# A change to a kernel

A Trainium2 kernel in raw Bass. Each change is traced through the code before it is run; then its result is given, and at the end why.

## The inputs

From the reference program:

~~~python
kernel_name = 'mk_flamingo_gated_d2_seqx_r4_58bd3a'
~~~

The reference program's inputs, by name, type and shape:

~~~text
x: float32 [8, 100, 512]
ctx_2048: float32 [8, 361, 512]
g_xattn: float32 [2]
g_ffn: float32 [2]
L0_xattn_wq: float32 [512, 2048]
L0_xattn_wk: float32 [512, 512]
L0_xattn_wv: float32 [512, 512]
L0_xattn_wo: float32 [2048, 512]
L0_xattn_wk_ctx: float32 [512, 512]
L0_xattn_wv_ctx: float32 [512, 512]
L0_xattn_q_norm_w: float32 [128]
L0_xattn_k_norm_w: float32 [128]
L0_ffn_w_fc: float32 [1280, 512]
L0_ffn_w_proj: float32 [512, 1280]
L1_xattn_Wq: float32 [512, 512]
L1_xattn_bq: float32 [512]
L1_xattn_Wkv: float32 [512, 1024]
L1_xattn_bkv: float32 [1024]
L1_xattn_Wp: float32 [512, 512]
L1_xattn_bp: float32 [512]
L1_ffn_gate_w: float32 [16, 512]
L1_ffn_w1: float32 [16, 512, 352]
L1_ffn_w2: float32 [16, 352, 512]
L1_ffn_sw1: float32 [1, 512, 352]
L1_ffn_sw2: float32 [1, 352, 512]
~~~

## The kernel

This version passes the check below. Parts that the changes do not touch are left out, as marked.

~~~python
from contextlib import ExitStack
import concourse.bass as bass
from concourse import mybir
F32 = mybir.dt.float32
BF16 = mybir.dt.bfloat16
ALU = mybir.AluOpType
ACT = mybir.ActivationFunctionType
AX = mybir.AxisListType.X
NB, T, D = 8, 100, 512
SC = 361
KC = D // 128
CROWS = (128, 128, 105)
NC = len(CROWS)
COFF = (0, 128, 256)
HQ, HKV, HD = 16, 4, 128
# ... lines 16 to 24 left out
H1, D1 = 16, 32
# ... lines 26 to 37 left out
def layer0_attention(nc, env, x, ctxT, wq, wk, wv, wo, wkc, wvc, qw, kw, cos, sin, gates):
    X, ident, gate = env["X"], env["ident"], env["gate"]
    with ExitStack() as ctx:
        def sb(name, shape, dt=F32):
            return ctx.enter_context(nc.sbuf_tensor("a_" + name, shape, dt))
        def ps(name, shape, dt=F32):
            return ctx.enter_context(nc.psum_tensor("a_" + name, shape, dt))
        def sem(name):
            return ctx.enter_context(nc.semaphore("a_" + name))
# ... lines 47 to 70 left out
        identb, mask = sb("identb", [T, T], BF16), sb("mask", [T, T], BF16)
        mx, nm = sb("mx", [T, HQ]), sb("nm", [T, HQ])
        den, rden = sb("den", [T, HQ]), sb("rden", [T, HQ])
# ... lines 74 to 77 left out
        pS = [ps(f"pS{i}", [128, 512]) for i in range(2)]
        pT = [ps(f"pT{i}", [128, 512]) for i in range(2)]
# ... lines 80 to 93 left out
        s_full, nm_ready = sem("s_full"), sem("nm_ready")
# ... lines 95 to 128 left out
        def _(pe):
            def piece(u, j, first=False):
# ... lines 131 to 152 left out
                else:
                    k = j - (K0 if j < VS else V0)
                    pe.wait_ge(ctx_in, 16 * (u + 1))
                    n, lhs = CROWS[k], [ctx_sb[:, c, COFF[k]:COFF[k] + CROWS[k]] for c in range(KC)]
# ... lines 157 to 167 left out
            def turns_and_values(b):
                pe.wait_ge(piece_dve, DVEP * b + KS)
                for g in range(HKV):
                    pe.wait_ge(turn_free, TURNS * b + g + 1)
                    for r in range(REP):
                        h = REP * g + r
                        mm = nc.tensor.transpose(pT[g % 2][:, r * T:(r + 1) * T], qr[:, h * HD:(h + 1) * HD],
# ... lines 175 to 179 left out
                for g in range(HKV):
                    pe.wait_ge(turn_free, TURNS * b + 4 + g + 1)
                    for c in range(4):
                        n = ROWS0[c]
                        mm = nc.tensor.transpose(pT[g % 2][:, OFF0[c]:OFF0[c] + n], kr[0:n, c, g * HD:(g + 1) * HD],
                                                 ident[0:n, 0:n])
                    mm.then_inc(turn_full, 1)
            def scores(b, h):
                pe.wait_ge(exp_done, HQ * b + h + 1)
                if h == 0:
                    pe.wait_ge(turn_free, 2 + TURNS * b + 8)
                nc.tensor.matmul(pS[h % 2][0:T, 0:KEYS0], qT[:, h, :], kT[:, h // REP, :], start=True, stop=False)
                nc.tensor.matmul(pS[h % 2][0:T, SC:KEYS0], identb[:], mask[:], start=False, stop=True)\
                    .then_inc(s_full, 1)
            def turn_probs(b, h):
                pe.wait_ge(p_ready, HQ * b + h + 1)
                pe.wait_ge(turn_free, TURNS * b + 8 + h + 1)
                for c in range(4):
                    n = ROWS0[c]
                    mm = nc.tensor.transpose(pT[h % 2][0:n, c * T:(c + 1) * T], P[:, h % 3, OFF0[c]:OFF0[c] + n],
                                             ident[0:T, 0:T])
                mm.then_inc(turn_full, 1)
            def values(b, g):
                pe.wait_ge(turn_free, 2 + TURNS * b + 8 + REP * (g + 1))
                pe.wait_ge(piece_act, ACTP * b + ACTP)
                pe.wait_ge(av_done, HKV * b + g + 1)
                for c in range(4):
                    n = ROWS0[c]
                    mm = nc.tensor.matmul(pV[:, 0:REP * T], v_sb[0:n, c, g * HD:(g + 1) * HD], PTs[0:n, g % 2, c, :],
                                          start=(c == 0), stop=(c == 3))
                mm.then_inc(pv_full, 1)
# ... lines 211 to 219 left out
            def batch(b, more):
                turns_and_values(b)
                for i in range(HQ + 5):
                    if i < HQ:
                        scores(b, i)
                    if more and i in SLOT:
                        piece(b + 1, SLOT[i])
                    if 2 <= i < HQ + 2:
                        turn_probs(b, i - 2)
                    if i >= 6 and (i - 6) % REP == 0:
                        values(b, (i - 6) // REP)
                    if i >= 8 and (i - 8) % REP == 0:
                        project_out(b, (i - 8) // REP)
            pe.sem_inc(pv_full, 2)
# ... lines 234 to 241 left out
        def _(act):
# ... lines 243 to 249 left out
            def batch(b, more):
                for g in range(HKV):
                    act.wait_ge(turn_full, TURNS * b + g + 1)
                    nc.scalar.copy(qT[:, REP * g:REP * (g + 1), :],
                                   pT[g % 2][:, 0:REP * T].rearrange("p (r t) -> p r t", r=REP)).then_inc(turn_free, 1)
# ... lines 255 to 257 left out
                for j in range(VS, VS + 4):
# ... lines 259 to 261 left out
                    nc.scalar.copy(v_sb[0:n, c, :], pR[j % 2][0:n, :]).then_inc(piece_act, 1)
                for g in range(HKV):
                    act.wait_ge(turn_full, TURNS * b + 4 + g + 1)
                    nc.scalar.copy(kT[:, g, :], pT[g % 2][:, 0:KEYS0]).then_inc(turn_free, 1)
                for i in range(HQ + 2):
                    if i < HQ:
                        act.wait_ge(nm_ready, HQ * b + i + 1)
                        nc.scalar.activation(P[:, i % 3, :], pS[i % 2][0:T, 0:KEYS0], ACT.Exp, bias=nm[:, i:i + 1],
                                             scale=qscale[:, i:i + 1], accum_out=den[:, i:i + 1]).then_inc(exp_done, 1)
                    if more and SLOT.get(i, XT) != XT:
                        squares(b + 1, SLOT[i])
                    if i >= 2:
# ... lines 274 to 277 left out
                        nc.scalar.copy(PTs[:, h // REP % 2, :, h % REP * T:(h % REP + 1) * T],
                                       pT[h % 2][:, 0:4 * T].rearrange("p (c t) -> p c t", c=4)).then_inc(turn_free, 1)
            act.sem_inc(turn_free, 2)
            act.sem_inc(exp_done, 2)
# ... lines 282 to 291 left out
        def _(dve):
            def normalise(b):
                nc.vector.tensor_scalar(xn[:], X[0:T, b, :], mv[:, b, 0:1], rstd[:, b, :], ALU.subtract, ALU.mult)\
                    .then_inc(xn_ready, 1)
            def rotate(dst, j, c_ap, s_ap):
# ... lines 297 to 299 left out
                nc.vector.tensor_tensor(a, p, c_ap[:].unsqueeze(1).to_broadcast([T, REP, HD]), ALU.mult)
                nc.vector.tensor_tensor(b_[:, :, 0:hf], p[:, :, hf:HD],
                                        s_ap[:, 0:hf].unsqueeze(1).to_broadcast([T, REP, hf]), ALU.mult)
                nc.vector.tensor_tensor(b_[:, :, hf:HD], p[:, :, 0:hf],
                                        s_ap[:, hf:HD].unsqueeze(1).to_broadcast([T, REP, hf]), ALU.mult)
                dve.drain()
                nc.vector.tensor_tensor(dst, t1[:], t2[:], ALU.add).then_inc(piece_dve, 1)
                dve.drain()
            def piece(u, j):
# ... lines 309 to 316 left out
                if j < KS:
                    nc.vector.tensor_reduce(qss[:, REP * (j - 1):REP * j], s, AX, ALU.add)
# ... lines 319 to 321 left out
                nc.vector.tensor_reduce(kss[0:n, HKV * c:HKV * (c + 1)], s, AX, ALU.add)
# ... lines 323 to 325 left out
                nc.vector.tensor_tensor(kr[0:n, c, :].rearrange("p (h d) -> p h d", d=HD),
                                        pR[j % 2][0:n, :].rearrange("p (h d) -> p h d", d=HD),
                                        kw_sb[0:n, :].unsqueeze(1).to_broadcast([n, HKV, HD]), ALU.mult)\
                    .then_inc(piece_dve, 1)
            def batch(b, more):
                dve.wait_ge(sqrt_done, b + 1)
                nc.vector.reciprocal(kscale[:], ksr[:])
                nc.vector.reciprocal(qscale[:], qsr[:])
                dve.drain()
                nc.vector.tensor_scalar(qscale[:], qscale[:], float(HD) ** 0.5, None, ALU.mult)
                for c in range(4):
                    n = ROWS0[c]
                    k3 = kr[0:n, c, :].rearrange("p (h d) -> p h d", d=HD)
                    mm = nc.vector.tensor_tensor(k3, k3, kscale[0:n, HKV * c:HKV * (c + 1)].unsqueeze(2)
                                                 .to_broadcast([n, HKV, HD]), ALU.mult)
                mm.then_inc(k_scaled, 1)
                dve.drain()
                nc.vector.tensor_scalar(nqscale[:], qscale[:], -1.0, None, ALU.mult)
                if more:
                    normalise(b + 1)
                dve.drain()
                for i in range(HQ + 5):
                    if i < HQ:
                        dve.wait_ge(s_full, HQ * b + i + 1)
                        nc.vector.tensor_reduce(mx[:, i:i + 1], pS[i % 2][0:T, 0:KEYS0], AX, ALU.max)
                        dve.drain()
                        nc.vector.tensor_tensor(nm[:, i:i + 1], mx[:, i:i + 1], nqscale[:, i:i + 1], ALU.mult)\
                            .then_inc(nm_ready, 1)
                    if 1 <= i <= HQ:
                        h = i - 1
                        dve.wait_ge(exp_done, 2 + HQ * b + h + 1)
                        nc.vector.reciprocal(rden[:, h:h + 1], den[:, h:h + 1])
                        dve.drain()
                        nc.vector.tensor_scalar(P[:, h % 3, :], P[:, h % 3, :], rden[:, h:h + 1], None, ALU.mult)\
                            .then_inc(p_ready, 1)
                    if more and i in SLOT:
# ... lines 362 to 372 left out
                nc.vector.scalar_tensor_tensor(X[0:T, b, :], pY[0:T, :], gate[0:T, 0:1], X[0:T, b, :],
                                               ALU.mult, ALU.add).then_inc(y_done, 1)
            dve.sem_inc(av_done, 1)
            dve.sem_inc(y_done, 1)
# ... lines 377 to 379 left out
            nc.vector.memset(pT[0][:], 0.0)
            nc.vector.memset(pT[1][:], 0.0)
            dve.wait_ge(small_in, 80)
            dve.drain()
            dve.sem_inc(gate_ready, 1)
            hf = HD // 2
            for w, c_ap, s_ap in ((qw_sb, qcos, qsin), (kw_sb, kcos, ksin)):
                nc.vector.tensor_tensor(c_ap[:], cos_sb[:], w[0:T, :], ALU.mult)
                nc.vector.tensor_tensor(s_ap[:, 0:hf], sin_sb[:, 0:hf], w[0:T, hf:HD], ALU.mult)
                nc.vector.tensor_tensor(s_ap[:, hf:HD], sin_sb[:, hf:HD], w[0:T, 0:hf], ALU.mult)
# ... lines 390 to 395 left out
            dve.sem_inc(var_ready, 1)
            dve.wait_ge(std_ready, 1)
            nc.vector.reciprocal(rstd[:], std[:])
# ... lines 399 to 406 left out
def layer0_ffn(nc, env, w_fcT, w_projT):
    X, ident, gate = env["X"], env["ident"], env["gate"]
    N = HALF * T
    with ExitStack() as ctx:
        def sb(name, shape, dt=F32):
            return ctx.enter_context(nc.sbuf_tensor("b_" + name, shape, dt))
        def ps(name, shape, dt=F32):
            return ctx.enter_context(nc.psum_tensor("b_" + name, shape, dt))
        def sem(name):
            return ctx.enter_context(nc.semaphore("b_" + name))
# ... lines 417 to 443 left out
        o_done = sem("o_done")
# ... lines 445 to 451 left out
        def _(pe):
# ... lines 453 to 465 left out
            with pe.Fori(0, 2) as f:
# ... lines 467 to 477 left out
                for j in range(HALF):
                    pe.wait_ge(o_done, HALF * f + j + 1)
# ... lines 480 to 487 left out
        def _(act):
            act.sem_inc(relu_ready, 2)
            act.wait_ge(var_ready, 1)
            nc.scalar.activation(std[:], mv[:, :, 1:2], ACT.Sqrt, bias=eps[:]).then_inc(std_ready, 1)
            def high(b):
                act.wait_ge(x_full, b + 1)
                nc.scalar.copy(xp[:, 0, :, b * T:(b + 1) * T], pX[b % 2][:, 0:KC * T].rearrange("p (c t) -> p c t", c=KC))\
                    .then_inc(xhi_ready, 1)
            def middle(b):
                act.wait_ge(xrest_ready, b + 1)
                nc.scalar.copy(xp[:, 1, :, b * T:(b + 1) * T], xrest[:, b % 2, :].rearrange("p (c t) -> p c t", c=KC))\
# ... lines 499 to 504 left out
            for i, w in enumerate((wf, wp)):
# ... lines 506 to 508 left out
                nc.scalar.activation(absw[:], w[:], ACT.Abs, accum_out=rowsum[:, i:i + 1]).then_inc(abs_done, 1)
            with act.Fori(0, 2) as f:
                for m in range(FC + 2):
# ... lines 512 to 515 left out
                    if 1 <= m <= FC:
                        act.wait_ge(sq_ready, 2 + FC * f + m)
                        nc.scalar.copy(hp[:, 0, m - 1, :], hid[:, (m - 1) % 2, :]).then_inc(hi_ready, 1)
                    if m >= 2:
                        act.wait_ge(rest_ready, 2 + FC * f + m - 1)
                        nc.scalar.copy(hp[:, 1, m - 2, :], rest[:, (m - 2) % 2, :]).then_inc(mid_ready, 1)
        @block.vector
        def _(dve):
            dve.sem_inc(o_done, 2)
# ... lines 525 to 531 left out
            dve.sem_inc(var_ready, 1)
            dve.wait_ge(std_ready, 1)
            nc.vector.reciprocal(rstd[:], std[:])
            dve.drain()
            def normalise(b):
                if b >= 2:
                    dve.wait_ge(x_full, b - 1)
                nc.vector.tensor_scalar(xn[:, b % 2, :], X[0:T, b, :], mv[:, b, 0:1], rstd[:, b, :],
                                        ALU.subtract, ALU.mult).then_inc(xn_ready, 1)
# ... lines 541 to 560 left out
            nc.vector.tensor_scalar(mean[:], pM[:, 0:2], 1.0 / (FH * D), 1e-5, ALU.mult, ALU.max)
            dve.drain()
            nc.vector.tensor_scalar(thr[:], mean[:], 0.7, None, ALU.mult)
            nc.vector.tensor_scalar(nthr[:], mean[:], -0.7, None, ALU.mult)
            nc.vector.tensor_tensor(scale[:], mean[:, 0:1], mean[:, 0:1], ALU.mult)
            dve.drain()
            nc.vector.tensor_tensor(scale[:], scale[:], mean[:, 1:2], ALU.mult)
            dve.drain()
            nc.vector.tensor_tensor(scale[:], scale[:], gate[:, 2:3], ALU.mult)
# ... lines 570 to 576 left out
            dve.sem_inc(sq_ready, 2)
            dve.sem_inc(rest_ready, 2)
            dve.sem_inc(lo_ready, 2)
            with dve.Fori(0, 2) as f:
                for m in range(FC + 2):
                    if m < FC:
                        dve.wait_ge(relu_ready, 2 + FC * f + m + 1)
                        dve.wait_ge(rest_ready, FC * f + m + 1)
                        nc.vector.tensor_tensor(hid[:, m % 2, :], relu[:, m % 2, :], relu[:, m % 2, :], ALU.mult)\
# ... lines 586 to 597 left out
                for j in range(HALF):
                    dve.wait_ge(o_full, HALF * f + j + 1)
                    nc.vector.scalar_tensor_tensor(X[0:T, HALF * f + j, :], pO[j % 2][0:T, :], scale[0:T, :],
                                                   X[0:T, HALF * f + j, :], ALU.mult, ALU.add).then_inc(o_done, 1)
def fake_quant_steps(nc, dve, absmax, step, inv, group_scale=1.0):
    nc.vector.tensor_scalar(step, absmax, group_scale / 127.0, 1e-8, ALU.mult, ALU.max)
    dve.drain()
    nc.vector.reciprocal(inv, step)
    dve.drain()
    if group_scale != 1.0:
        nc.vector.tensor_scalar(inv, inv, group_scale, None, ALU.mult)
        dve.drain()
def layer1_context(nc, env, ctxT, Wkv, bkv):
    X, mv, rstd = env["X"], env["mv"], env["rstd"]
    K3T, V, vstep = env["K3T"], env["V"], env["vstep"]
    NCH = NB * NC
    with ExitStack() as ctx:
        def sb(name, shape, dt=F32):
            return ctx.enter_context(nc.sbuf_tensor("c_" + name, shape, dt))
        def ps(name, shape, dt=F32):
            return ctx.enter_context(nc.psum_tensor("c_" + name, shape, dt))
        def sem(name):
            return ctx.enter_context(nc.semaphore("c_" + name))
        scratch = env["scratch"]
        wkv = scratch[:, 0:KC * 1024].rearrange("p (c n) -> p c n", c=KC)
        ctx_sb = [scratch[:, KC * (1024 + i * SC):KC * (1024 + (i + 1) * SC)].rearrange("p (c n) -> p c n", c=KC)
# ... lines 624 to 628 left out
        amax, step, inv = sb("amax", [128, H1]), sb("step", [128, H1]), sb("inv", [128, H1])
        k3 = sb("k3", [128, 2, H1, 3 * D1], BF16)
        vmax, vall, vinv = sb("vmax", [128, D]), sb("vall", [128, D]), sb("vinv", [128, D])
        stats, std, eps = sb("stats", [T, 6]), sb("std", [T, NB, 1]), sb("eps", [T, 1])
        identb = env["identb"]
        pK = [ps(f"pK{i}", [128, 512]) for i in range(2)]
        pV = [ps(f"pV{i}", [128, 512]) for i in range(2)]
        pT = [[ps(f"pT{i}{j}", [128, 512]) for j in range(2)] for i in range(2)]
# ... lines 637 to 648 left out
        BODY = 2 * NC
        @block.sync
        def _(sp):
# ... lines 652 to 655 left out
            with sp.Fori(1, NB // 2) as w:
                for i in range(2):
                    sp.wait_ge(kv_full, BODY * w - BODY + NC * (i + 1))
                    sp.dma_start(ctx_sb[i], ctxT[2 * w + i]).then_inc(ctx_in[i], 16)
        @block.gpsimd
        def _(pool):
            nc.gpsimd.memset(identb[:], 0.0)
            pool.drain()
            nc.gpsimd.affine_select(out=identb[:], in_=identb[:], compare_op=ALU.not_equal, fill=1.0, base=0,
# ... lines 665 to 668 left out
        def _(pe):
            def turn(w, k):
                n = CROWS[k % NC]
                pe.wait_ge(lo_ready, 1 + BODY * w + k + 1)
                pe.wait_ge(copied, 2 * (BODY * w + k) + 2)
                for j in range(2):
                    out = pT[k % 2][j][:].bitcast(BF16)
                    for r in range(8):
                        mm = nc.tensor.transpose(out[0:96, r * 128:r * 128 + n], k3[0:n, k % 2, 8 * j + r, :],
                                                 identb[0:n, 0:n])
                mm.then_inc(turned, 1)
            pe.sem_inc(turned, 2)
            pe.wait_ge(w_in, 16)
            pe.wait_ge(ident_ready, 1)
            with pe.Fori(0, NB // 2) as w:
                for k in range(BODY):
                    i, c = k // NC, k % NC
# ... lines 686 to 689 left out
                    for half, out in ((0, pK[k % 2]), (1, pV[k % 2])):
                        for d in range(KC):
                            mm = nc.tensor.matmul(out[0:n, :], ctx_sb[i][:, d, COFF[c]:COFF[c] + n],
# ... lines 693 to 698 left out
        def _(act):
            act.sem_inc(copied, 4)
            act.wait_ge(var_ready, 1)
            nc.scalar.activation(std[:], mv[:, :, 1:2], ACT.Sqrt, bias=eps[:]).then_inc(std_ready, 1)
            with act.Fori(0, NB // 2) as w:
                for k in range(BODY + 1):
                    if k < BODY:
                        n = CROWS[k % NC]
                        act.wait_ge(kq_ready, BODY * w + k + 1)
                        act.wait_ge(turned, BODY * w + k + 1)
                        nc.scalar.copy(k3[0:n, k % 2, :, 0:D1], kq[0:n, :].rearrange("p (h d) -> p h d", d=D1))\
# ... lines 710 to 712 left out
                        nc.scalar.activation(absv[0:n, :], Vf[0:n, 2 * NC * w + k, :], ACT.Abs).then_inc(abs_ready, 1)
                        act.wait_ge(rest_ready, BODY * w + k + 1)
                        nc.scalar.copy(k3[0:n, k % 2, :, D1:2 * D1], rest[0:n, :].rearrange("p (h d) -> p h d", d=D1))\
                            .then_inc(mid_ready, 1)
                    if k >= 1:
                        q = k - 1
                        n = CROWS[q % NC]
                        act.wait_ge(turned, 2 + BODY * w + q + 1)
                        at = 2 * SC * w + SC * (q // NC) + COFF[q % NC]
                        for j in range(2):
                            nc.scalar.copy(K3T[:, 8 * j:8 * j + 8, bass.ds(at, n)],
                                           pT[q % 2][j][:].bitcast(BF16).rearrange("p (r t) -> p r t", t=128)[0:96, :, 0:n])\
                                .then_inc(copied, 1)
        @block.vector
        def _(dve):
            dve.sem_inc(kv_read, 2)
            dve.sem_inc(lo_ready, 1)
# ... lines 730 to 738 left out
            dve.sem_inc(var_ready, 1)
            dve.wait_ge(std_ready, 1)
            nc.vector.reciprocal(rstd[:], std[:])
            with dve.Fori(0, NB // 2) as w:
                for k in range(BODY):
                    i, c = k // NC, k % NC
                    n = CROWS[c]
                    heads = lambda t: t[0:n, :].rearrange("p (h d) -> p h d", d=D1)
                    wide = lambda t: t[0:n, :].unsqueeze(2).to_broadcast([n, H1, D1])
                    dve.wait_ge(kv_full, BODY * w + k + 1)
                    nc.vector.tensor_tensor(kb[0:n, :], pK[k % 2][0:n, :], bias[0:n, 0:D], ALU.add)
                    dve.drain()
                    nc.vector.tensor_reduce(amax[0:n, :], heads(kb), AX, ALU.max, apply_absolute_value=True)
                    dve.drain()
                    fake_quant_steps(nc, dve, amax[0:n, :], step[0:n, :], inv[0:n, :])
                    nc.vector.tensor_tensor(heads(kb), heads(kb), wide(inv), ALU.mult)
                    dve.drain()
                    nc.vector.tensor_scalar(kb[0:n, :], kb[0:n, :], MAGIC, -MAGIC, ALU.add, ALU.add)
                    dve.drain()
                    nc.vector.tensor_tensor(heads(kq), heads(kb), wide(step), ALU.mult).then_inc(kq_ready, 1)
                    ch = 2 * NC * w + NC * i + c
                    nc.vector.tensor_tensor(Vf[0:n, ch, :], pV[k % 2][0:n, :], bias[0:n, D:2 * D], ALU.add)\
# ... lines 761 to 763 left out
                    nc.vector.tensor_tensor(heads(rest), heads(kq), k3[0:n, k % 2, :, 0:D1], ALU.subtract)\
# ... lines 765 to 769 left out
                    nc.vector.tensor_tensor(k3[0:n, k % 2, :, 2 * D1:3 * D1], heads(rest), k3[0:n, k % 2, :, D1:2 * D1],
                                            ALU.subtract).then_inc(lo_ready, 1)
            dve.drain()
            dve.sem_inc(vmax_ready, 1)
            dve.wait_ge(vall_ready, 1)
            fake_quant_steps(nc, dve, vall[:], vstep[:], vinv[:])
            with dve.Fori(0, NB) as b:
                for c in range(NC):
                    n = CROWS[c]
                    v = Vf[0:n, NC * b + c, :]
                    nc.vector.tensor_tensor(v, v, vinv[0:n, :], ALU.mult)
                    dve.drain()
                    nc.vector.tensor_scalar(V[0:n, NC * b + c, :], v, MAGIC, -MAGIC, ALU.add, ALU.add)
def layer1_attention(nc, env, Wq, bq, Wp, bp):
    X, gate, ident, identb, mv, rstd = (env[k] for k in ("X", "gate", "ident", "identb", "mv", "rstd"))
    K3T, V, vstep = env["K3T"], env["V"], env["vstep"]
    HK = KEYS1 // 2
    LN255 = 5.541263545158426
    SCALE = float(D1) ** -0.5
    NCH, G = NB * NC, 8
    with ExitStack() as ctx:
        def sb(name, shape, dt=F32):
            return ctx.enter_context(nc.sbuf_tensor("d_" + name, shape, dt))
        def ps(name, shape, dt=F32):
            return ctx.enter_context(nc.psum_tensor("d_" + name, shape, dt))
        def sem(name):
            return ctx.enter_context(nc.semaphore("d_" + name))
        wq, wp = sb("wq", [128, KC, D]), sb("wp", [128, KC, D])
        bq_sb, bp_sb = sb("bq", [T, D]), sb("bp", [T, D])
        xn, xnT = sb("xn", [T, D]), sb("xnT", [128, KC, T])
        qb = sb("qb", [T, D])
        amax, qinv = sb("amax", [T, H1]), sb("qinv", [T, H1])
# ... lines 802 to 808 stand in the diff
        IT = sb("IT", [128, 2, NCH, T], BF16)
        O, OT, y = sb("O", [T, D]), sb("OT", [128, KC, T]), sb("y", [T, D])
        pS = [ps("pA", [128, 1536]), ps("pB", [128, 1536])]
        pT = [ps(f"pT{i}", [128, 512]) for i in range(2)]
        w_in, bias_in = sem("w_in"), sem("bias_in")
        xn_ready, xnT_ready, q3_ready, q_ready = sem("xn_s"), sem("xnT_s"), sem("q3_s"), sem("q_s")
        s_full = [sem("sA_full"), sem("sB_full")]
        e_done = [sem("eA_done"), sem("eB_done")]
        nm_ready = sem("nm_ready")
# ... lines 818 to 840 stand in the diff
        assert len(order(True)) % 2 == 0
        def full(eng, at, base, name):
            bank, k = at[name]
            eng.wait_ge(t_full[bank], base + k + 1)
            return bank
        @block.sync
        def _(sp):
            sp.dma_start(wq[:], Wq.rearrange("(c p) n -> p c n", p=128)).then_inc(w_in, 16)
            sp.dma_start(bq_sb[:], bq.partition_broadcast(T)).then_inc(bias_in, 16)
            sp.dma_start(bp_sb[:], bp.partition_broadcast(T)).then_inc(bias_in, 16)
            sp.dma_start(wp[:], Wp.rearrange("(c p) n -> p c n", p=128)).then_inc(w_in, 16)
        @block.tensor
        def _(pe):
            def take(at, base, name):
                bank, k = at[name]
                pe.wait_ge(t_free[bank], base + k + 1)
                return bank
            def turn_x(at, base, t):
                bank = take(at, base, "x")
                pe.wait_ge(xn_ready, t + 1)
                for c in range(KC):
                    mm = nc.tensor.transpose(pT[bank][:, c * T:(c + 1) * T], xn[:, c * 128:(c + 1) * 128], ident[0:T, 0:T])
                mm.then_inc(t_full[bank], 1)
            def project_q(at, base, t):
                bank = take(at, base, "q")
                pe.wait_ge(xnT_ready, t + 1)
                for c in range(KC):
                    mm = nc.tensor.matmul(pT[bank][0:T, :], xnT[:, c, :], wq[:, c, :], start=(c == 0), stop=(c == KC - 1))
                mm.then_inc(t_full[bank], 1)
            def turn_q(at, base, t):
                pe.wait_ge(q3_ready, t + 1)
                for j, name in enumerate(("q3a", "q3b")):
                    bank = take(at, base, name)
                    out = pT[bank][:].bitcast(BF16)
                    for r in range(8):
# ... lines 876 to 901 stand in the diff
                bank = take(at, base, ("v", h))
                for ch in range(NCH):
                    n = CROWS[ch % NC]
# ... lines 905 to 912 stand in the diff
                mm.then_inc(t_full[bank], 1)
                bank = take(at, base, "y")
                pe.wait_ge(OT_ready, t + 1)
                for c in range(KC):
                    mm = nc.tensor.matmul(pT[bank][0:T, :], OT[:, c, :], wp[:, c, :], start=(c == 0), stop=(c == KC - 1))
# ... lines 918 to 944 stand in the diff
        @block.scalar
        def _(act):
            def copy_x(at, base, t):
                bank = full(act, at, base, "x")
                nc.scalar.copy(xnT[:], pT[bank][:, 0:KC * T].rearrange("p (c t) -> p c t", c=KC)).then_inc(t_free[bank], 1)
# ... lines 950 to 956 stand in the diff
                                   pT[bank][:].bitcast(BF16)[0:96, 0:8 * T].rearrange("p (r t) -> p r t", t=T))\
# ... lines 958 to 989 stand in the diff
                act.sem_inc(OT_ready, 1)
            for s in range(2):
                act.sem_inc(e_done[s], 1)
                act.sem_inc(t_free[s], 1)
# ... lines 994 to 1000 stand in the diff
        @block.vector
        def _(dve):
            heads = lambda t_: t_[:].rearrange("p (h d) -> p h d", d=D1)
            def normalise(t):
                nc.vector.tensor_scalar(xn[:], X[0:T, t, :], mv[:, t, 0:1], rstd[:, t, :], ALU.subtract, ALU.mult)\
                    .then_inc(xn_ready, 1)
            def quantise_q(at, base, t):
                bank = full(dve, at, base, "q")
                nc.vector.tensor_tensor(qb[:], pT[bank][0:T, :], bq_sb[:], ALU.add).then_inc(t_free[bank], 1)
                dve.drain()
                nc.vector.tensor_reduce(amax[:], heads(qb), AX, ALU.max, apply_absolute_value=True)
                dve.drain()
                fake_quant_steps(nc, dve, amax[:], qnew[:], qinv[:], SCALE)
                nc.vector.tensor_tensor(heads(qb), heads(qb), qinv[:].unsqueeze(2).to_broadcast([T, H1, D1]), ALU.mult)
                dve.drain()
                nc.vector.tensor_scalar(q3[:], heads(qb).unsqueeze(2).to_broadcast([T, H1, 3, D1]), MAGIC, -MAGIC,
                                        ALU.add, ALU.add).then_inc(q3_ready, 1)
            def steps(t):
                nc.vector.tensor_copy(qstep[:], qnew[:])
                nc.vector.tensor_scalar(nqstep[:], qnew[:], -1.0, None, ALU.mult)
                dve.drain()
            def maxima(t, h):
                for s in range(2):
                    dve.wait_ge(s_full[s], H1 * t + h + 1)
                    nc.vector.tensor_reduce(mx[:, 2 * (h % 2) + s:2 * (h % 2) + s + 1], pS[s][0:T, 0:HK], AX, ALU.max)
                dve.drain()
                a, b_ = mx[:, 2 * (h % 2):2 * (h % 2) + 1], mx[:, 2 * (h % 2) + 1:2 * (h % 2) + 2]
                nc.vector.tensor_tensor(a, a, b_, ALU.max)
                dve.drain()
                nc.vector.tensor_scalar(nm[:, h % 2:h % 2 + 1], a, nqstep[:, h:h + 1], LN255, ALU.mult, ALU.add)\
                    .then_inc(nm_ready, 1)
            def rounds(t, h):
# ... lines 1033 to 1073 stand in the diff
            dve.drain()
            normalise(0)
            at = places(FIRST)
            quantise_q(at, 0, 0)
# ... lines 1078 to 1083 stand in the diff
def layer1_moe(nc, env, gate_wT, w1, w2):
    X, gate, ident = env["X"], env["gate"], env["ident"]
    N = HALF * T
    GR, GS = 4, 4
    with ExitStack() as ctx:
        def sb(name, shape, dt=F32):
            return ctx.enter_context(nc.sbuf_tensor("e_" + name, shape, dt))
        def ps(name, shape, dt=F32):
            return ctx.enter_context(nc.psum_tensor("e_" + name, shape, dt))
        def sem(name):
            return ctx.enter_context(nc.semaphore("e_" + name))
        NW = 2
        w1_sb = [sb(f"w1{i}", [128, KC, EH]) for i in range(NW)]
        w2_sb = [sb(f"w2{i}", [128, len(EROWS), D]) for i in range(NW)]
        gw = sb("gw", [128, KC, NE])
        xn = sb("xn", [T, 2, D])
        xT = sb("xT", [128, KC, NB * T])
        hT = sb("hT", [128, 2, len(EROWS), N])
# ... lines 1102 to 1121 left out
        o_done = sem("o_done")
# ... lines 1123 to 1126 left out
        def number(e, i):
            return e if isinstance(e, int) else NW * e + i
# ... lines 1129 to 1144 left out
        def _(pe):
            pe.sem_inc(o_full, OPER)
# ... lines 1147 to 1161 left out
            def hidden_half(e, i, half):
                if half == 0:
                    pe.wait_ge(w_in[i], 48 * (e // NW + 1) if isinstance(e, int) else 48 * (e + 1))
# ... lines 1165 to 1171 left out
            def output_half(e, i, half):
                pe.wait_ge(h_ready, 3 + HPER * number(e, i) + NM * (half + 1))
                for j in range(HALF):
                    k = HALF * half + j
                    pe.wait_ge(o_done, OPER * number(e, i) + k + 1)
# ... lines 1177 to 1191 left out
        def _(act):
            act.sem_inc(h_ready, 3)
            act.wait_ge(var_ready, 1)
            nc.scalar.activation(std[:], mv[:, :, 1:2], ACT.Sqrt, bias=eps[:]).then_inc(std_ready, 1)
            for b in range(NB):
                act.wait_ge(x_full, b + 1)
                nc.scalar.copy(xT[:, :, b * T:(b + 1) * T], pX[b % 2][:, 0:KC * T].rearrange("p (c t) -> p c t", c=KC))\
# ... lines 1199 to 1216 left out
        def _(dve):
# ... lines 1218 to 1225 left out
            dve.sem_inc(var_ready, 1)
            dve.wait_ge(std_ready, 1)
            nc.vector.reciprocal(rstd[:], std[:])
            dve.drain()
            for b in range(NB):
                if b >= 2:
                    dve.wait_ge(x_full, b - 1)
                nc.vector.tensor_scalar(xn[:, b % 2, :], X[0:T, b, :], mv[:, b, 0:1], rstd[:, b, :],
                                        ALU.subtract, ALU.mult).then_inc(xn_ready, 1)
            dve.wait_ge(score_ready, 1)
            s4 = score[:].rearrange("p b (g k) -> p (b g) k", k=GS)
            op(nc.vector.tensor_tensor(pair[:, :, 0:3], s4[:, :, 0:3], s4[:, :, 1:4], ALU.add))
            op(nc.vector.tensor_tensor(pair[:, :, 3:5], s4[:, :, 0:2], s4[:, :, 2:4], ALU.add))
            op(nc.vector.tensor_tensor(pair[:, :, 5:6], s4[:, :, 0:1], s4[:, :, 3:4], ALU.add))
            op(nc.vector.tensor_reduce(gscore[:].rearrange("p b g -> p (b g)"), pair[:], AX, ALU.max))
            def rank_of(rank_, cmp_, v, n):
                op(nc.vector.memset(rank_[:], 0.0))
                for j in range(n):
                    if j + 1 < n:
                        nc.vector.tensor_tensor(cmp_[:, :, j + 1:n], v[:, :, j:j + 1].to_broadcast([T, NB, n - j - 1]),
                                                v[:, :, j + 1:n], ALU.is_ge)
                    if j:
                        nc.vector.tensor_tensor(cmp_[:, :, 0:j], v[:, :, j:j + 1].to_broadcast([T, NB, j]),
                                                v[:, :, 0:j], ALU.is_gt)
                    op(nc.vector.memset(cmp_[:, :, j:j + 1], 0.0))
                    op(nc.vector.tensor_tensor(rank_[:], rank_[:], cmp_[:], ALU.add))
            rank_of(grank, gcmp, gscore, GR)
            op(nc.vector.tensor_scalar(grank[:], grank[:], 2.0, None, ALU.is_lt))
            op(nc.vector.tensor_tensor(s4, s4, grank[:].rearrange("p b g -> p (b g)").unsqueeze(2)
                                       .to_broadcast([T, NB * GR, GS]), ALU.mult))
            rank_of(rank, cmp, score, NE)
            op(nc.vector.tensor_scalar(rank[:], rank[:], 2.0, None, ALU.is_lt))
            op(nc.vector.tensor_tensor(score[:], score[:], rank[:], ALU.mult))
            op(nc.vector.tensor_reduce(total[:], score[:], AX, ALU.add))
            op(nc.vector.tensor_scalar(total[:], total[:], 1e-20, None, ALU.add))
            op(nc.vector.reciprocal(total[:], total[:]))
            op(nc.vector.memset(weight[:], 1.0))
            op(nc.vector.tensor_tensor(weight[:, :, 0:NE], score[:], total[:].to_broadcast([T, NB, NE]), ALU.mult))
            op(nc.vector.tensor_scalar(weight[:], weight[:], gate[0:T, 3:4], None, ALU.mult))
            dve.sem_inc(o_done, 4)
            def expert(e, i):
                at = number(e, i)
                for k in range(NB):
                    dve.wait_ge(o_full, OPER + OPER * at + k + 1)
                    nc.vector.scalar_tensor_tensor(X[0:T, k, :], pO[k % 4][0:T, :], weight[:, k, bass.ds(at, 1)],
                                                   X[0:T, k, :], ALU.mult, ALU.add).then_inc(o_done, 1)
                dve.drain()
                dve.sem_inc(w_used[i], 1)
# ... lines 1274 to 1277 left out
def build(nc, dram, out, stop="E"):
    with ExitStack() as ctx:
        X = ctx.enter_context(nc.sbuf_tensor("X", [128, NB, D], F32))
        ident = ctx.enter_context(nc.sbuf_tensor("ident", [128, 128], F32))
        gate = ctx.enter_context(nc.sbuf_tensor("gate", [128, 4], F32))
# ... lines 1283 to 1287 left out
        with ExitStack() as inner:
            def sb(name, shape, dt=F32):
                env[name] = inner.enter_context(nc.sbuf_tensor(name, shape, dt))
            sb("mv", [T, NB, 2])
            sb("rstd", [T, NB, 1])
            sb("identb", [128, 128], BF16)
            sb("vstep", [128, D])
            sb("K3T", [96, H1, KEYS1], BF16)
            sb("scratch", [128, KC * (1024 + 2 * SC)])
            env["V"] = env["scratch"][:, 0:NB * NC * D // 2].bitcast(BF16).rearrange("p (c n) -> p c n", n=D)
# ... lines 1298 to 1301 left out
def store_out(nc, env, out):
    X = env["X"]
# ... lines 1304 to 1316 left out
def kernel(**inputs):
# ... lines 1318 to 1323 left out
    data = {
        "x": a["x"],
        "ctxT": a["ctx_2048"].transpose(0, 2, 1).reshape(NB, KC, 128, SC).transpose(0, 2, 1, 3),
# ... lines 1327 to 1349 left out
~~~

## The check

Each version is built for the chip and then run in the instruction-level simulator with its race detector on. The run must end, and the outputs must be finite and agree with the reference within bounds. A version can fail by a data race, a semaphore race, a deadlock, NaN or inf, wrong values, a read of memory that it has not written, or a refusal by the build. The simulator fills memory that was never written with NaN and refuses most reads of bytes that still belong to an earlier tile.

## Change 1, to the kernel above

~~~diff
--- before.py
+++ after.py
@@ -802,7 +802,8 @@
         qnew, qstep, nqstep = sb("qnew", [T, H1]), sb("qstep", [T, H1]), sb("nqstep", [T, H1])
         q3 = sb("q3", [T, H1, 3, D1], BF16)
         Q3T = sb("Q3T", [96, H1, T], BF16)
-        mx, nm, den, rden = sb("mx", [T, 4]), sb("nm", [T, 2]), sb("den", [T, 2, 2]), sb("rden", [T, 2])
+        mx, nm, den, rden = sb("mx", [T, 4]), sb("nm", [T, 2]), sb("den", [T, H1, 2]), sb("rden", [T, H1, 1])
+        dsum = sb("dsum", [T, H1, 2])
         E = sb("E", [T, 2, KEYS1])
         PAD = 128 - CROWS[-1]
         I = sb("I", [T, 2, KEYS1 + PAD], BF16)
@@ -818,23 +819,26 @@
         rounded = sem("rounded")
         t_full = [sem("t0_full"), sem("t1_full")]
         t_free = [sem("t0_free"), sem("t1_free")]
-        o_done = sem("o_done")
+        o_done, O_ready = sem("o_done"), sem("O_ready")
         OT_ready = sem("OT_s")
         block = ctx.enter_context(nc.Block())
         FIRST = ["x", "q", "q3a", "q3b"]
+        LAG = 2
         def unit(h):
             return [("t", h, 0), ("t", h, 1), ("t", h, 2), ("v", h)]
         def order(more):
             out = []
-            for i in range(1, H1):
+            for i in range(LAG, H1):
                 if more and i == 4:
                     out.append("x")
                 if more and i == 6:
                     out.append("q")
-                if more and i == H1 - 1:
-                    out += ["q3a", "q3b"]
-                out += unit(i - 1)
-            return out + unit(H1 - 1) + ["o", "y"]
+                out += unit(i - LAG)
+            if more:
+                out += ["q3a", "q3b"]
+            for h in range(H1 - LAG, H1):
+                out += unit(h)
+            return out + ["o", "y"]
         def places(names):
             return {name: (n % 2, n // 2) for n, name in enumerate(names)}
         PER = len(order(True)) // 2
@@ -876,26 +880,25 @@
                         mm = nc.tensor.transpose(out[0:96, r * T:(r + 1) * T],
                                                  q3[:, 8 * j + r, :, :].rearrange("p a d -> p (a d)"), identb[0:T, 0:T])
                     mm.then_inc(t_full[bank], 1)
-            def scores(t, h):
-                if h == 0:
+            def scores(t, h, s):
+                if h == 0 and s == 0:
                     pe.wait_ge(q_ready, 2 * (t + 1))
-                for s in range(2):
-                    pe.wait_ge(e_done[s], H1 * t + h + 1)
-                    for a in range(0, HK, 512):
-                        n = min(512, HK - a)
-                        mm = nc.tensor.matmul(pS[s][0:T, a:a + n], Q3T[:, h, :], K3T[:, h, s * HK + a:s * HK + a + n],
-                                              start=True, stop=True)
-                    mm.then_inc(s_full[s], 1)
-            def turn_probs(at, base, t, h):
-                pe.wait_ge(rounded, 2 + H1 * t + h + 1)
-                for g in range(3):
-                    bank = take(at, base, ("t", h, g))
-                    out = pT[bank][:].bitcast(BF16)
-                    for r in range(G):
-                        ch = G * g + r
-                        key = SC * (ch // NC) + COFF[ch % NC]
-                        mm = nc.tensor.transpose(out[:, r * T:(r + 1) * T], I[:, h % 2, key:key + 128], identb[0:T, 0:T])
-                    mm.then_inc(t_full[bank], 1)
+                pe.wait_ge(e_done[s], H1 * t + h + 1)
+                for a in range(0, HK, 512):
+                    n = min(512, HK - a)
+                    mm = nc.tensor.matmul(pS[s][0:T, a:a + n], Q3T[:, h, :], K3T[:, h, s * HK + a:s * HK + a + n],
+                                          start=True, stop=True)
+                mm.then_inc(s_full[s], 1)
+            def turn_probs(at, base, t, h, g):
+                if g == 0:
+                    pe.wait_ge(rounded, 2 + H1 * t + h + 1)
+                bank = take(at, base, ("t", h, g))
+                out = pT[bank][:].bitcast(BF16)
+                for r in range(G):
+                    ch = G * g + r
+                    key = SC * (ch // NC) + COFF[ch % NC]
+                    mm = nc.tensor.transpose(out[:, r * T:(r + 1) * T], I[:, h % 2, key:key + 128], identb[0:T, 0:T])
+                mm.then_inc(t_full[bank], 1)
             def values(at, base, t, h):
                 bank, k = at[("t", h, 2)]
                 pe.wait_ge(t_free[bank], 1 + base + k + 1)
@@ -905,8 +908,17 @@
                     mm = nc.tensor.matmul(pT[bank][0:T, 0:D1], IT[0:n, h % 2, ch, :], V[0:n, ch, h * D1:(h + 1) * D1],
                                           start=(ch == 0), stop=(ch == NCH - 1))
                 mm.then_inc(t_full[bank], 1)
+            def slot(at, base, t, h, new=None):
+                turn_probs(at, base, t, h, 0)
+                if new:
+                    scores(*new, 0)
+                turn_probs(at, base, t, h, 1)
+                if new:
+                    scores(*new, 1)
+                turn_probs(at, base, t, h, 2)
+                values(at, base, t, h)
             def project_out(at, base, t):
-                pe.wait_ge(o_done, 2 + H1 * (t + 1))
+                pe.wait_ge(O_ready, t + 1)
                 bank = take(at, base, "o")
                 for c in range(KC):
                     mm = nc.tensor.transpose(pT[bank][:, c * T:(c + 1) * T], O[:, c * 128:(c + 1) * 128], ident[0:T, 0:T])
@@ -918,27 +930,25 @@
                 mm.then_inc(t_full[bank], 1)
             def tile(t, more):
                 at, base = places(order(more)), PER * t + len(FIRST) // 2
-                for i in range(1, H1):
-                    scores(t, i)
+                for i in range(LAG, H1):
                     if more and i == 4:
                         turn_x(at, base, t + 1)
                     if more and i == 6:
                         project_q(at, base, t + 1)
-                    if more and i == H1 - 1:
-                        turn_q(at, base, t + 1)
-                    turn_probs(at, base, t, i - 1)
-                    values(at, base, t, i - 1)
+                    slot(at, base, t, i - LAG, (t, i))
                 if more:
-                    scores(t + 1, 0)
-                turn_probs(at, base, t, H1 - 1)
-                values(at, base, t, H1 - 1)
+                    turn_q(at, base, t + 1)
+                for i in range(LAG):
+                    slot(at, base, t, H1 - LAG + i, (t + 1, i) if more else None)
                 project_out(at, base, t)
             pe.wait_ge(w_in, 32)
             at = places(FIRST)
             turn_x(at, 0, 0)
             project_q(at, 0, 0)
             turn_q(at, 0, 0)
-            scores(0, 0)
+            for i in range(LAG):
+                scores(0, i, 0)
+                scores(0, i, 1)
             with pe.Fori(0, NB - 1) as t:
                 tile(t, True)
             tile(NB - 1, False)
@@ -950,7 +960,8 @@
                 act.drain()
                 act.sem_inc(xnT_ready, 1)
             def copy_q(at, base, t):
-                act.wait_ge(s_full[1], H1 * t) if not (isinstance(t, int) and t == 0) else None
+                if not (isinstance(t, int) and t == 0):
+                    act.wait_ge(s_full[1], H1 * t)
                 for j, name in enumerate(("q3a", "q3b")):
                     bank = full(act, at, base, name)
                     nc.scalar.copy(Q3T[:, 8 * j:8 * j + 8, :],
@@ -958,32 +969,41 @@
                         .then_inc(t_free[bank], 1)
                 act.drain()
                 act.sem_inc(q_ready, 2)
-            def exps(t, h):
+            def exps(t, h, between=None):
                 act.wait_ge(nm_ready, H1 * t + h + 1)
                 act.wait_ge(rounded, H1 * t + h + 1)
                 for s in range(2):
                     nc.scalar.activation(E[:, h % 2, s * HK:(s + 1) * HK], pS[s][0:T, 0:HK], ACT.Exp,
                                          bias=nm[:, h % 2:h % 2 + 1], scale=qstep[:, h:h + 1],
-                                         accum_out=den[:, h % 2, s:s + 1]).then_inc(e_done[s], 1)
+                                         accum_out=den[:, h, s:s + 1]).then_inc(e_done[s], 1)
+                    if s == 0 and between:
+                        between()
             def copy_probs(at, base, t, h):
-                act.wait_ge(o_done, H1 * t + h + 1)
                 for g in range(3):
                     bank = full(act, at, base, ("t", h, g))
-                    nc.scalar.copy(IT[:, h % 2, G * g:G * (g + 1), :],
-                                   pT[bank][:].bitcast(BF16)[:, 0:G * T].rearrange("p (r t) -> p r t", t=T))\
-                        .then_inc(t_free[bank], 1)
+                    nc.scalar.copy(IT[:, h % 2, G * g:G * (g + 1), :].rearrange("p r t -> p (r t)").bitcast(F32),
+                                   pT[bank][:, 0:G * T // 2]).then_inc(t_free[bank], 1)
+            def outputs(at, base, t, h):
+                bank = full(act, at, base, ("v", h))
+                nc.scalar.copy(O[:, h * D1:(h + 1) * D1], pT[bank][0:T, 0:D1]).then_inc(t_free[bank], 1)
             def tile(t, more):
                 at, base = places(order(more)), PER * t + len(FIRST) // 2
-                for i in range(1, H1):
-                    exps(t, i)
+                for i in range(LAG, H1):
                     if more and i == 4:
                         copy_x(at, base, t + 1)
-                    if more and i == H1 - 1:
-                        copy_q(at, base, t + 1)
-                    copy_probs(at, base, t, i - 1)
+                    copy_probs(at, base, t, i - LAG)
+                    exps(t, i, lambda: outputs(at, base, t, i - LAG))
                 if more:
-                    exps(t + 1, 0)
-                copy_probs(at, base, t, H1 - 1)
+                    copy_q(at, base, t + 1)
+                for i in range(LAG):
+                    h = H1 - LAG + i
+                    copy_probs(at, base, t, h)
+                    if more:
+                        exps(t + 1, i, lambda: outputs(at, base, t, h))
+                    else:
+                        outputs(at, base, t, h)
+                act.drain()
+                act.sem_inc(o_done, 1)
                 bank = full(act, at, base, "o")
                 nc.scalar.copy(OT[:], pT[bank][:, 0:KC * T].rearrange("p (c t) -> p c t", c=KC)).then_inc(t_free[bank], 1)
                 act.drain()
@@ -994,7 +1014,8 @@
             at = places(FIRST)
             copy_x(at, 0, 0)
             copy_q(at, 0, 0)
-            exps(0, 0)
+            for i in range(LAG):
+                exps(0, i)
             with act.Fori(0, NB - 1) as t:
                 tile(t, True)
             tile(NB - 1, False)
@@ -1033,41 +1054,42 @@
                 dve.wait_ge(e_done[1], 1 + H1 * t + h + 1)
                 nc.vector.tensor_scalar(I[:, h % 2, 0:KEYS1], E[:, h % 2, :], MAGIC, -MAGIC, ALU.add, ALU.add)\
                     .then_inc(rounded, 1)
-                nc.vector.tensor_tensor(rden[:, h % 2:h % 2 + 1], den[:, h % 2, 0:1], den[:, h % 2, 1:2], ALU.add)
-                dve.drain()
-                nc.vector.reciprocal(rden[:, h % 2:h % 2 + 1], rden[:, h % 2:h % 2 + 1])
-                dve.drain()
-            def outputs(at, base, t, h):
-                bank = full(dve, at, base, ("v", h))
-                nc.vector.scalar_tensor_tensor(O[:, h * D1:(h + 1) * D1], pT[bank][0:T, 0:D1], rden[:, h % 2:h % 2 + 1],
-                                               vstep[0:T, h * D1:(h + 1) * D1], ALU.mult, ALU.mult).then_inc(t_free[bank], 1)
-                dve.drain()
-                dve.sem_inc(o_done, 1)
+            def finish(t):
+                nc.vector.tensor_tensor(rden[:], dsum[:, :, 0:1], dsum[:, :, 1:2], ALU.add)
+                dve.drain()
+                nc.vector.reciprocal(rden[:], rden[:])
+                dve.wait_ge(o_done, t + 1)
+                nc.vector.tensor_tensor(O[:], O[:], vstep[0:T, :], ALU.mult)
+                dve.drain()
+                nc.vector.tensor_tensor(heads(O), heads(O), rden[:].to_broadcast([T, H1, D1]), ALU.mult)\
+                    .then_inc(O_ready, 1)
             def tile(t, more):
                 at, base = places(order(more)), PER * t + len(FIRST) // 2
-                for i in range(1, H1):
+                for i in range(LAG, H1):
+                    if more and i == 6:
+                        quantise_q(at, base, t + 1)
                     maxima(t, i)
-                    if i >= 2:
-                        outputs(at, base, t, i - 2)
                     rounds(t, i - 1)
                     if more and i == 2:
                         normalise(t + 1)
-                    if more and i == 6:
-                        quantise_q(at, base, t + 1)
+                dve.wait_ge(e_done[1], 1 + H1 * t + H1)
+                nc.vector.tensor_copy(dsum[:], den[:])
                 if more:
-                    dve.wait_ge(e_done[1], 1 + H1 * t + H1)
                     steps(t + 1)
                     maxima(t + 1, 0)
-                outputs(at, base, t, H1 - 2)
                 rounds(t, H1 - 1)
-                outputs(at, base, t, H1 - 1)
+                if more:
+                    maxima(t + 1, 1)
+                    rounds(t + 1, 0)
+                else:
+                    dve.drain()
+                finish(t)
                 bank = full(dve, at, base, "y")
                 nc.vector.tensor_tensor(y[:], pT[bank][0:T, :], bp_sb[:], ALU.add).then_inc(t_free[bank], 1)
                 dve.drain()
                 nc.vector.scalar_tensor_tensor(X[0:T, t, :], y[:], gate[0:T, 1:2], X[0:T, t, :], ALU.mult, ALU.add)
                 dve.drain()
             dve.sem_inc(rounded, 2)
-            dve.sem_inc(o_done, 2)
             for i in range(2):
                 nc.vector.memset(I[:, i, KEYS1:KEYS1 + PAD], 0.0)
             dve.wait_ge(bias_in, 32)
@@ -1078,6 +1100,8 @@
             dve.drain()
             steps(0)
             maxima(0, 0)
+            maxima(0, 1)
+            rounds(0, 0)
             with dve.Fori(0, NB - 1) as t:
                 tile(t, True)
             tile(NB - 1, False)
~~~

### Trace

1. Hunks in order.
- Buffers: `den` becomes [T, H1, 2], `rden` [T, H1, 1], and `dsum` is new.
- `O_ready` is added. `order` gets `LAG = 2`, with q3a/q3b placed before units 14 and 15.
- PE: `scores` takes one half `s`, `turn_probs` takes one `g`, and `slot` interleaves them. `project_out` waits on `O_ready`.
- ACT: `exps` takes a `between`. `copy_probs` loses its `o_done` wait and copies pairs as F32. `outputs` moves here, and `o_done` rises once per tile.
- DVE: `rounds` loses the `rden` work, `finish` is new, `quantise_q` moves ahead of `maxima(t, 6)`, and the `o_done` priming is removed. The prologue gains `maxima(0, 1)` and `rounds(0, 0)`.

2. Sizes. Growth per partition is den +112, rden +56 and dsum +128 bytes, so 296 in all. The large tensors sum as follows: K3T 92416, scratch 27936, E 23104, I 11644, IT 9600, X 16384, wq+wp 16384, biases 4096, xn+xnT 3648, qb 2048, q3+Q3T 6272, O+OT+y 5696, ident+identb+vstep 2816. That is 222044, plus a few hundred small bytes, against 229376. Over 6 KiB stays free. PSUM is unchanged: 3+3+2 banks.

3. `order(True)`. Units 0,1 take 0-7, x is 8, unit 2 is 9-12, unit 3 is 13-16, q is 17, unit 4 starts at 18, and unit 13 is 54-57. Then q3a is 58, q3b 59, unit 14 is 60-63, unit 15 is 64-67, o is 68, y is 69. Length 70, so PER = 35 and the even-length assert holds. The PE calls run x before slot 2, q before slot 4, turn_q after slot 13, then slots 14, 15, o, y: the same list. With base = 35t+2 both banks count alike. The last tile has 66 names, still alternating.

4. Does any pT bank get refilled early, or never? Each fill waits for the preceding free on that bank. T(h,1) follows v(h-1) on its bank, freed by `outputs(h-1)` on ACT inside `exps(h+1)`, after half 0. That exp needs nm(h+1), whose scores were issued in the preceding slot. For T(4,1), at 19 on bank 1, the earlier user is q at 17, freed by DVE in `quantise_q`. Could DVE sit in `maxima(t, 6)` instead, which needs scores(6,1) issued after T(4,1)? The new order puts `quantise_q` first, so the cycle does not form.

5. Can `quantise_q` itself get its data? `project_q` needs xnT from `copy_x` at i=4, which needs `normalise(t + 1)` at i=2. Its bank's earlier user is t(3,2), copied by ACT at i=5. None of that needs DVE's trip 6.

6. Middle trip, i=7. PE T(5,0) needs `rounded` 2+16t+6, from `rounds(5)` on DVE trip 6. scores(7,0) needs e_done[0] = 16t+8: priming 1 plus exps 0..6. `exps(7)` waits for `rounded` 16t+8, which is priming 2 plus rounds 0..5, so E[1] is free. `maxima(7)` overwrites nm[1], last read by exps(5); `rounds(5)` already waited for that exp.

7. The old I-buffer protection passed through DVE `outputs`; is I[h%2] still safe? `rounds(i-1)` overwrites what slot i-3 transposed. It follows `maxima(i)`, which waits for s_full[1] of head i, issued after slot i-3; the Trainium skill's TensorE page has matmuls complete in program order. On the last tile `rounds(7, 15)` has no later maxima. Its e_done[1] = 129 comes from an exp issued after `outputs(13)`, whose t_full wait followed values(13). Safe there too.

8. The removed wait in `copy_probs` kept IT[h%2] from being overwritten before values(h-2) read it. ACT now runs `outputs(h-2)`, which waits for that values matmul, before `copy_probs(h)`. Thus the removed line is replaced by `full(act, at, base, ("v", h))`.

9. Tile end with t=0. `copy_q` waits s_full[1] >= 16, the last Q3T reader of tile 0. PE slot 14 then issues scores(1,0) after `q_ready` 4 and e_done 17. DVE waits e_done[1] 17, copies den, runs steps, `maxima(1, 0)`, `rounds(0, 15)` (rounded 18). T(15,0) needs 18; scores(1,1) needs exps(1,0), which needs nm 17 and rounded 17. exps(1,1) needs nm 18 and rounded 18. All these precede the `o_done` wait in DVE order. ACT then raises `o_done` to 1, DVE raises `O_ready` to 1, PE transposes O, and ACT and DVE take o and y. No cycle.

10. den reuse: exps(t+1,0) overwrites den[:,0,:]. Its nm_ready comes after `nc.vector.tensor_copy(dsum[:], den[:])` and the drain inside `steps`. The last tile drains explicitly before `finish`. Inside `finish`, the reciprocal of rden has a drain before it, and the drain after the vstep multiply covers its reader. All 16 heads' den entries are written before the copy.

11. O: ACT writes 16 slices, drains, and increments; DVE waits, multiplies twice, and `O_ready` rides on the last multiply. The next tile's `outputs(0)` on ACT comes after its wait for "o", which PE signals after reading O. rden broadcasts [T,16,1] to [T,16,32], matching `heads(O)`. Algebraically the result equals the old O*rden*vstep.

12. The F32 copy: 8*100 bf16 is 1600 bytes, or 400 words, matching `0:G * T // 2`. Offsets 4800 and 1600g divide by 4. All 128 rows and 800 columns are written by eight transposes, the pad coming from the memset. Is the Copy bit-exact on pairs? Values are integers 0 to 255 in bf16, so no NaN pattern arises in the high half. A zero high half with a nonzero low half is an fp32 subnormal, for example 0x0000437F. The activation-table page reports hardware matching its evaluation steps bitwise on subnormals for the functions tested; it does not name a Copy flush. The Trainium skill does not say how the simulator treats them. If they flushed, many probabilities beside a zero high half would vanish. No printed evidence makes them flush.

13. Prologue: scores(0,0), then scores(0,1) after exps(0,0), `maxima(0, 1)`, `rounds(0, 0)`. ACT's two exps need rounded 1 and 2, both met by priming once `dve.sem_inc(rounded, 2)` runs. exps(0,2) needs 3, given by `rounds(0, 0)`. The first tile then starts with `rounds(t, 1)`, one round per head.

14. Weighing: bank counts, buffer reuse, head lag and tile boundary close by hand. The riskiest new access is the F32 view of bf16 pairs; its size and alignment close with `pT[bank][:, 0:G * T // 2]`, leaving subnormal treatment as the residue, which would show as wrong values. The forecast is a pass.

Verdict before the run: it passes the check (chance of passing: 86 in 100).

### Result

The version passed the check.

## Why change 1 passed

A near version deadlocked:

~~~text
DeadlockException: Deadlock detected!
simulate(): machine quiescent with 29 timeline(s) still parked — deadlock:
  core 0 I-3987: parked on SemWait { wait: SyncWait { sync_type: semaphore, id: 189, ant_name: Some("d_t1_free"), wait_mode: sem_ge_reg, wait_value: None, wait_reg: Some("PE_tmp_3971") }, receive_overhead_ns: 29 }
  core 0 I-5936: parked on SemWait { wait: SyncWait { sync_type: semaphore, id: 187, ant_name: Some("d_t1_full"), wait_mode: sem_ge_reg, wait_value: None, wait_reg: Some("Activation_tmp_5931") }, receive_overhead_ns: 8 }
[cut]
~~~

From that version to this one:

~~~diff
--- before.py
+++ after.py
@@ -1067,10 +1067,10 @@
                 at, base = places(order(more)), PER * t + len(FIRST) // 2
                 for i in range(LAG, H1):
+                    if more and i == 6:
+                        quantise_q(at, base, t + 1)
                     maxima(t, i)
                     rounds(t, i - 1)
                     if more and i == 2:
                         normalise(t + 1)
-                    if more and i == 6:
-                        quantise_q(at, base, t + 1)
                 dve.wait_ge(e_done[1], 1 + H1 * t + H1)
                 nc.vector.tensor_copy(dsum[:], den[:])
~~~

The easiest place to break is DVE trip `i == 6` in a tile with `more`. The code's rule: a pT bank is refilled only after its previous user frees it, and each engine issues in program order.

`q` is name 17, on bank 1. The next name on that bank is `("t", 4, 1)`, name 19. In `slot`, PE issues `turn_probs(at, base, t, h, 1)` between the two halves of `scores`. So the half `scores(*new, 1)` of head 6 comes only after `take` has seen bank 1 freed by the `q` reader, `quantise_q`.

In this version DVE calls `quantise_q(at, base, t + 1)` before `maxima(t, i)`. It needs only `project_q`, which PE issues before slot 4, so bank 1 is freed and PE goes on.

The near version put the call after `maxima` and `rounds`. There DVE waits in `maxima(t, 6)` for `s_full[1]`, PE waits for bank 1, and bank 1 waits for DVE. The message shows I-3987 parked on `d_t1_free`, likely `("t", 4, 1)`, and I-5936, on ACT, parked on `d_t1_full`, likely its copy of the same name. The DVE wait is not among the printed lines.

The trace in hindsight. Step 4 decided it: it asked about `maxima(t, 6)` and closed the cycle with the new order; step 5 rightly showed `quantise_q` can be fed.

One statement in step 4 is false as a general rule: "T(h,1) follows v(h-1) on its bank". In `order(True)` head 2's follows `x` (8 then 10) and head 14's follows `q3b` (59 then 61); head 0's follows the earlier tile's `y`, or in tile 0 the `q3b` of `FIRST`. Only head 4's exception, `q`, was treated.

Step 2 measured against 229376 bytes, while the SBUF page gives about 208 KiB usable; its listed 222044 exceeds that. The build accepted the kernel, which settles space for this build. The subnormal doubt of step 12 is settled for the simulator and these inputs; on a chip it is not run.

To carry over. When a matmul engine's work is interleaved more finely over shared PSUM banks, find for each refill the engine that frees the bank, and check that this engine is not first waiting for work queued behind the refill.
